# A change to a kernel

A Trainium2 kernel in raw Bass. Each change is traced through the code before it is run; then its result is given, and at the end why.

## The inputs

From the reference program:

~~~python
kernel_name = 'mk_xattn_ffn_d1_seqx_r8_70d7e3'
~~~

The reference program's inputs, by name, type and shape:

~~~text
x: float32 [128, 64, 128]
ctx_1024: float32 [128, 64, 128]
L0_xattn_W_diff: float32 [128, 128]
L0_xattn_b_diff: float32 [128]
L0_xattn_ln_g: float32 [128]
L0_xattn_ln_b: float32 [128]
L0_xattn_W1: float32 [512, 128]
L0_xattn_b1: float32 [512]
L0_xattn_W2: float32 [128, 512]
L0_xattn_b2: float32 [128]
L0_ffn_weight: float32 [128, 128]
L0_ffn_bias: float32 [128]
~~~

## The kernel

This version passes the check below.

~~~python
from contextlib import ExitStack
import concourse.bass as bass
from concourse import mybir
F32 = mybir.dt.float32
F32R = mybir.dt.float32r
BF16 = mybir.dt.bfloat16
F16 = mybir.dt.float16
F8 = mybir.dt.float8e4
ALU = mybir.AluOpType
ACT = mybir.ActivationFunctionType
AX = mybir.AxisListType
P = 128
LN_EPS = 1e-5
PROB_EPS = 1e-8
TANH_GAIN, TANH_SHIFT = 0.499, 0.5
E4M3FN_MAX = 448.0
E4M3_SAFE = 128.0
class Chunk:
    def __init__(self, half, odd, lag, chunks):
        self.n = 2 * half + (odd - lag)
        self.pair = half + (odd - lag) // 2
        self.buf = (odd - lag) % 2
        self.live = not isinstance(half, int) or 0 <= self.n < chunks
def wait(eng, sem, count):
    if isinstance(count, int) and count <= 0:
        return
    eng.wait_ge(sem, count)
def is_chunk(k, n):
    return isinstance(k.n, int) and k.n == n
def run_steps(eng, chunks, last_lag, step):
    for n in range(chunks + last_lag):
        step(lambda lag, n=n: Chunk(n // 2, n % 2, lag, chunks))
def xattn_ffn_kernel(nc, x, ctx_in, W_diff, b_diff, ln_g, ln_b, W1, b1, W2, b2, Wf, bf, out):
    B, S, D = x.shape
    HID = W1.shape[0]
    HB = HID // P
    assert D == P and 2 * S == P
    T = B * S // P
    G = 4
    C = G * D
    NC = T // G
    EPW = 256
    x_d = x.rearrange("b s d -> (b s) d").rearrange("(c t p) d -> c p t d", t=G, p=P)
    ctx_d = ctx_in.rearrange("b s d -> (b s) d").rearrange("(c t p) d -> c p t d", t=G, p=P)
    out_d = out.rearrange("b s d -> (b s) d").rearrange("(c t p) d -> c p t d", t=G, p=P)
    with ExitStack() as ctx:
        def sb(name, shape, dt=F32):
            return ctx.enter_context(nc.sbuf_tensor(name, shape, dt))
        def sem(name):
            return ctx.enter_context(nc.semaphore(name))
        bank = [ctx.enter_context(nc.psum_tensor(f"bank{i}", [P, 512], F32)) for i in range(8)]
        X = sb("X", [P, T * D])
        TQK = sb("TQK", [P, 2 * T * D])
        TQ = TQK[:, 0:T * D]
        TK = TQK[:, T * D:2 * T * D]
        F = sb("F", [P, T * D])
        PV = sb("PV", [P, T * (D + 1)])
        SUM = sb("SUM", [P, 2 * T])
        SUMQ, SUMK = SUM[:, 0:T], SUM[:, T:2 * T]
        NORM = sb("NORM", [P, 2 * T])
        RNORM = sb("RNORM", [P, 2 * T])
        GAINQ = sb("GAINQ", [P, T])
        GAINK = sb("GAINK", [P, T])
        HALFK = sb("HALFK", [P, T])
        SHIFT = sb("SHIFT", [P, T])
        NRATIO = sb("NRATIO", [P, T])
        LRATIO = sb("LRATIO", [P, T])
        VARF = NRATIO
        RSTDF = HALFK
        ident = sb("ident", [P, P])
        half_c = sb("half_c", [P, 1])
        pow_c = sb("pow_c", [P, 2 * G])
        eps_c = sb("eps_c", [P, 2 * G])
        WdT = sb("WdT", [P, D])
        W1h = sb("W1h", [P, HID], F32R)
        W1l = sb("W1l", [P, HID], F32R)
        b1c = sb("b1c", [P, HB])
        b1_raw = sb("b1_raw", [P, HB])
        W2T = sb("W2T", [P, HB * D])
        Wf8 = sb("Wf8", [P, D], F8)
        WfT = sb("WfT", [P, D], BF16)
        ident8 = sb("ident8", [P, P], F8)
        rows = sb("rows", [P, 5 * D])
        bd_r, b2_r, g_r, b_r, bf_r = (rows[:, i * D:(i + 1) * D] for i in range(5))
        Wf_raw = bd_r
        sel = sb("sel", [P, P], F32R)
        bd_hl = sb("bd_hl", [P, D], F32R)
        row_mean = sb("row_mean", [P, 1])
        g_col = sb("g_col", [P, 1])
        b_col = sb("b_col", [P, 1])
        LN_c = sb("LN_c", [P, 4 * C])
        ctx_c = LN_c[:, 0:2 * C]
        q_c = sb("q_c", [P, 2 * C])
        vT_c = sb("vT_c", [P, 2 * C])
        diff_c, dT_c = q_c, vT_c
        lT_c = sb("lT_c", [P, 2 * C])
        E_c = sb("E_c", [P, 2 * C])
        hTh = sb("hTh", [P, 2 * C], F32R)
        hTl = sb("hTl", [P, 2 * C], F32R)
        xstat = sb("xstat", [P, 2 * G * 6])
        xmv = sb("xmv", [P, 2 * G * 2])
        xgap = sb("xgap", [P, 2 * G])
        xvar = sb("xvar", [P, 2 * G])
        xrstd = sb("xrstd", [P, 2 * G])
        nrden = sb("nrden", [P, 2 * G])
        sso = sb("sso", [P, 2 * G])
        ovar = sb("ovar", [P, 2 * G])
        orstd = sb("orstd", [P, 2 * G])
        hid_c = TQ[:, 0:2 * HB * C]
        h_c = q_c
        xq_c = ctx_c[:, 0:C // 2].bitcast(F8)
        xqT_c = ctx_c[:, C:2 * C].bitcast(BF16)
        r16_c = LN_c[:, 2 * C:3 * C].bitcast(F16)
        Wd_raw = E_c[:, 0:D]
        W1_raw, W1u = LN_c[:, 2 * C:2 * C + HB * D], LN_c[:, 3 * C:3 * C + HID]
        W2_raw = lT_c[:, 0:HID]
        wq = [SUM[:, :], NORM[:, :], RNORM[:, :]]
        centre = E_c[:, D:2 * D]
        sel_raw = E_c[:, 2 * D:3 * D]
        VT_B, P_B = (bank[0], bank[7]), (bank[1], bank[2], bank[6])
        D_B, L_B, S_B, EP_B = bank[2], bank[3], (bank[4], bank[7]), ((bank[5], bank[6]), (bank[0], bank[1]))
        M1_B, M2_B, HT_B, XQ_B, FF_B = (bank[0], bank[1]), (bank[2], bank[3]), bank[4], bank[5], bank[6]
        def chunk(t, k, width=C):
            return t[:, bass.ds(k.n * width, width)] if not isinstance(k.n, int) else t[:, k.n * width:(k.n + 1) * width]
        def buf(t, k, width=C):
            return t[:, k.buf * width:(k.buf + 1) * width]
        def tile(t, k, i):
            return t[:, k.buf * C + i * D:k.buf * C + (i + 1) * D]
        def tanh_both(k):
            sides = TQK[:, :].rearrange("p (s c) -> p s c", s=2)
            at = k.n * C
            return sides[:, :, bass.ds(at, C)] if not isinstance(at, int) else sides[:, :, at:at + C]
        def ln_tile(side, k, i):
            at = (2 * k.buf + side) * C + i * D
            return LN_c[:, at:at + D]
        def tiles(ap):
            return ap.rearrange("p (t d) -> p t d", d=D)
        def per_tile(t, k, i=0, n=G):
            at = k.n * G + i
            return t[:, bass.ds(at, n)] if not isinstance(at, int) else t[:, at:at + n]
        def all_tile(t, k, i, width=D, stride=D):
            at = (k.n * G + i) * stride
            return t[:, bass.ds(at, width)] if not isinstance(at, int) else t[:, at:at + width]
        def over_tiles(row):
            return row.unsqueeze(1).broadcast_to([P, G, D])
        def over_features(col):
            return col.unsqueeze(2).broadcast_to([P, G, D])
        def pv_chunk(k):
            w = D + 1
            at = k.n * G * w
            ap = PV[:, bass.ds(at, G * w)] if not isinstance(at, int) else PV[:, at:at + G * w]
            return ap.rearrange("p (t w) -> p t w", w=w)[:, :, 0:D]
        wd_in, bd_in, rows_in, w_in, wf_in, consts = (
            sem("wd_in"), sem("bd_in"), sem("rows_in"), sem("w_in"), sem("wf_in"), sem("consts"))
        row_step, bd_ready, b1_ready = sem("row_step"), sem("bd_ready"), sem("b1_ready")
        br_in, sel_step, sel_ready, hl_step, bd_hl_ready = (
            sem("br_in"), sem("sel_step"), sem("sel_ready"), sem("hl_step"), sem("bd_hl_ready"))
        rows_ready, wd_ps, wd_sb, w_ps, w_sb = (
            sem("rows_ready"), sem("wd_ps"), sem("wd_sb"), sem("w_ps"), sem("w_sb"))
        b1_ps, w_done, wf_step, wf_q, wf_ps, wf_sb, e_zero = (
            sem("b1_ps"), sem("w_done"), sem("wf_step"), sem("wf_q"), sem("wf_ps"), sem("wf_sb"),
            sem("e_zero"))
        b2_added = [sem(f"b2_added{i}") for i in range(3)]
        bf_added = [sem(f"bf_added{i}") for i in range(3)]
        x_in = [sem(f"x_in{i}") for i in range(2)]
        ctx_sem = [sem(f"ctx_in{i}") for i in range(2)]
        x_bn, x_halves, x_terms = sem("x_bn"), sem("x_halves"), sem("x_terms")
        x_var, x_rstd, xb_ready = sem("x_var"), sem("x_rstd"), sem("xb_ready")
        q_ready, pb_ps, pq_ready = sem("q_ready"), sem("pb_ps"), sem("pq_ready")
        tanh_k, tanh_q = sem("tanh_k"), sem("tanh_q")
        vT_ps, vT_sb, P_ps, P_sb = sem("vT_ps"), sem("vT_sb"), sem("P_ps"), sem("P_sb")
        norm_step, halfk_ready, norms, lratio = sem("norm_step"), sem("halfk_ready"), sem("norms"), sem("lratio")
        kscaled = sem("kscaled")
        kpart, ln_ready, diff_ready, lr_ready = sem("kpart"), sem("ln_ready"), sem("diff_ready"), sem("lr_ready")
        dT_ps, dT_sb, lT_ps, lT_sb = sem("dT_ps"), sem("dT_sb"), sem("lT_ps"), sem("lT_sb")
        s_ps, e_ready, ep_ps, rden, f_ready = sem("s_ps"), sem("e_ready"), sem("ep_ps"), sem("rden"), sem("f_ready")
        fvar_ready, feps_ready = sem("fvar_ready"), sem("feps_ready")
        h_ready, hT_ps, hi_ready, lo_ready = sem("h_ready"), sem("hT_ps"), sem("hi_ready"), sem("lo_ready")
        m1_ps, gelu_ready, m2_ps, o_ready = sem("m1_ps"), sem("gelu_ready"), sem("m2_ps"), sem("o_ready")
        fln_ready, frstd, ovar_ready, oeps_ready, orstd_ready = (
            sem("fln_ready"), sem("frstd"), sem("ovar_ready"), sem("oeps_ready"), sem("orstd_ready"))
        xn_ready, x1_ready, x1_bn, x1_halves, x1_terms, x1_var, x1_rstd = (
            sem("xn_ready"), sem("x1_ready"), sem("x1_bn"), sem("x1_halves"), sem("x1_terms"), sem("x1_var"),
            sem("x1_rstd"))
        xq_ready, xqT_ps, xqT_sb, ff_ps, r16_ready, y_ready = (
            sem("xq_ready"), sem("xqT_ps"), sem("xqT_sb"), sem("ff_ps"), sem("r16_ready"), sem("y_ready"))
        stored = sem("stored")
        CONSTS = 8
        EARLY = NC - 2
        block = ctx.enter_context(nc.Block())
        @block.sync
        def _(sp):
            def load(k):
                wait(sp, tanh_k, k.n - 1)
                wait(sp, vT_ps, k.n - 1)
                sp.dma_start(tiles(buf(ctx_c, k)), ctx_d[k.n]).then_inc(ctx_sem[k.buf], 16)
                wait(sp, x_var, k.n - 1)
                sp.dma_start(tiles(chunk(X, k)), x_d[k.n]).then_inc(x_in[k.buf], 16)
            for n in range(2):
                load(Chunk(0, n, 0, NC))
            sp.dma_start(W1_raw.rearrange("p (j d) -> p j d", d=D),
                         W1.rearrange("(j p) d -> p j d", p=P)).then_inc(w_in, 16)
            sp.dma_start(W2_raw, W2).then_inc(w_in, 16)
            sp.dma_start(g_col[:, :], ln_g.unsqueeze(1), allow_slow_non_contiguous=True).then_inc(w_in, 16)
            sp.dma_start(b_col[:, :], ln_b.unsqueeze(1), allow_slow_non_contiguous=True).then_inc(w_in, 16)
            sp.dma_start(b1_raw[:, :], b1.rearrange("(j p) -> p j", p=P),
                         allow_slow_non_contiguous=True).then_inc(w_in, 16)
            for n in range(2, 4):
                load(Chunk(n // 2, n % 2, 0, NC))
            for row, vec in ((b2_r, b2), (g_r, ln_g), (bf_r, bf)):
                sp.dma_start(row, vec.unsqueeze(0).broadcast_to([P, D])).then_inc(rows_in, 16)
            for n in range(4, NC):
                load(Chunk(n // 2, n % 2, 0, NC))
            sp.wait_ge(bd_hl_ready, 1)
            sp.dma_start(Wf_raw, Wf).then_inc(wf_in, 16)
            def store(k):
                wait(sp, y_ready, k.n + 1)
                sp.dma_start(out_d[k.n], tiles(chunk(F, k))).then_inc(stored, 16)
            for n in range(NC):
                store(Chunk(n // 2, n % 2, 0, NC))
            sp.wait_ge(stored, 16 * NC)
        @block.gpsimd
        def _(pool):
            pool.memset(ident[:, :], 0.0).then_inc(consts, 1)
            pool.wait_ge(consts, 1)
            pool.affine_select(out=ident[:, :], in_=ident[:, :], compare_op=ALU.not_equal, fill=1.0,
                               base=0, pattern=[[-1, P]], channel_multiplier=1).then_inc(consts, 1)
            pool.memset(pow_c[:, :], -0.5).then_inc(consts, 1)
            pool.wait_ge(consts, 3)
            pool.tensor_scalar(centre, ident[:, :], -1.0 / D, None, ALU.add).then_inc(consts, 1)
            pool.memset(eps_c[:, :], LN_EPS).then_inc(consts, 1)
            pool.tensor_copy(ident8[:, :], ident[:, :], saturate=False).then_inc(consts, 1)
            pool.memset(half_c[:, :], TANH_SHIFT).then_inc(consts, 1)
            pool.memset(PV[:, :].rearrange("p (t w) -> p t w", w=D + 1)[:, :, D:D + 1], -1.0).then_inc(consts, 1)
            def phase1(at):
                k = at(0)
                if k.live:
                    pool.wait_ge(x_var, k.n + 1)
                    wait(pool, q_ready, k.n - 1)
                    pool.tensor_tensor(buf(xrstd, k, G), buf(xvar, k, G), pow_c[:, 0:G], ALU.pow).then_inc(x_rstd, 1)
                k = at(1)
                if k.live:
                    pool.wait_ge(q_ready, k.n + 1)
                    if is_chunk(k, 0):
                        pool.wait_ge(br_in, 16)
                    pool.tensor_tensor(tiles(chunk(X, k)), tiles(chunk(X, k)), over_tiles(b_r),
                                       ALU.add).then_inc(xb_ready, 1)
                if is_chunk(k, 2):
                    pool.wait_ge(w_ps, 1)
                    pool.wait_ge(sel_ready, 1)
                    pool.memset(E_c[:, :], 0.0).then_inc(e_zero, 1)
            run_steps(pool, NC, 1, phase1)
            def phase2(at):
                k = at(0)
                if k.live:
                    wait(pool, dT_ps, k.n - 1)
                    if is_chunk(k, EARLY):
                        pool.wait_ge(norms, 2)
                    pool.tensor_tensor(tiles(buf(diff_c, k)), tiles(chunk(TK, k)),
                                       over_features(per_tile(GAINK, k)), ALU.mult).then_inc(kscaled, 1)
                    pool.wait_ge(kscaled, k.n + 1)
                    pool.tensor_tensor(tiles(buf(diff_c, k)), tiles(buf(diff_c, k)),
                                       over_features(per_tile(SHIFT, k)), ALU.add).then_inc(kpart, 1)
            pool.wait_ge(norms, 1)
            run_steps(pool, NC, 0, phase2)
            n = [0]
            def link(ins):
                n[0] += 1
                ins.then_inc(wf_step, 1)
                pool.wait_ge(wf_step, n[0])
            pool.wait_ge(wf_in, 16)
            link(pool.tensor_scalar(wq[0], Wf_raw, E4M3FN_MAX, -E4M3FN_MAX, ALU.min, ALU.max))
            link(pool.tensor_scalar(wq[1], wq[0], E4M3_SAFE, -E4M3_SAFE, ALU.min, ALU.max))
            link(pool.tensor_copy(Wf8[:, :], wq[1], saturate=False))
            link(pool.tensor_copy(wq[1], Wf8[:, :]))
            link(pool.tensor_scalar(wq[2], wq[0], 0.5, None, ALU.mult))
            link(pool.tensor_copy(Wf8[:, :], wq[2], saturate=False))
            link(pool.tensor_copy(wq[2], Wf8[:, :]))
            link(pool.tensor_scalar(wq[2], wq[2], 2.0, None, ALU.mult))
            link(pool.tensor_tensor(wq[0], wq[0], wq[0], ALU.mult))
            link(pool.tensor_scalar(wq[0], wq[0], E4M3_SAFE * E4M3_SAFE, None, ALU.is_gt))
            link(pool.tensor_tensor(wq[2], wq[2], wq[1], ALU.subtract))
            link(pool.tensor_tensor(wq[2], wq[2], wq[0], ALU.mult))
            pool.tensor_tensor(wq[1], wq[1], wq[2], ALU.add).then_inc(wf_q, 1)
            def phase3(at):
                k = at(0)
                if k.live:
                    pool.wait_ge(h_ready, k.n + 1)
                    pool.dma_start(tiles(chunk(F, k)), over_tiles(b2_r), accum_op=ALU.add).then_inc(b2_added[k.n % 3], 16)
                k = at(2)
                if k.live:
                    pool.wait_ge(ovar_ready, k.n + 1)
                    wait(pool, xn_ready, k.n - 1)
                    pool.tensor_tensor(buf(ovar, k, G), buf(sso, k, G), eps_c[:, 0:G], ALU.add).then_inc(oeps_ready, 1)
                    pool.wait_ge(oeps_ready, k.n + 1)
                    pool.tensor_tensor(buf(orstd, k, G), buf(ovar, k, G), pow_c[:, 0:G], ALU.pow).then_inc(orstd_ready, 1)
                k = at(4)
                if k.live:
                    pool.wait_ge(xq_ready, k.n + 1)
                    pool.dma_start(tiles(chunk(F, k)), over_tiles(bf_r), accum_op=ALU.add).then_inc(bf_added[k.n % 3], 16)
                k = at(3)
                if k.live:
                    pool.wait_ge(x1_var, k.n + 1)
                    wait(pool, xq_ready, k.n - 1)
                    pool.tensor_tensor(buf(xrstd, k, G), buf(xvar, k, G), pow_c[:, 0:G], ALU.pow).then_inc(x1_rstd, 1)
            late = slice(EARLY * G, NC * G)
            pool.wait_ge(fvar_ready, NC)
            pool.tensor_tensor(VARF[:, late], VARF[:, late], eps_c[:, :], ALU.add).then_inc(feps_ready, 1)
            pool.wait_ge(feps_ready, 1)
            pool.tensor_tensor(RSTDF[:, late], VARF[:, late], pow_c[:, :], ALU.pow).then_inc(frstd, 1)
            pool.wait_ge(rows_ready, 1)
            run_steps(pool, NC, 4, phase3)
        @block.scalar
        def _(act):
            act.dma_start(Wd_raw, W_diff).then_inc(wd_in, 16)
            act.dma_start(bd_r, b_diff.unsqueeze(0).broadcast_to([P, D])).then_inc(bd_in, 16)
            act.dma_start(b_r, ln_b.unsqueeze(0).broadcast_to([P, D])).then_inc(br_in, 16)
            act.wait_ge(wd_ps, 1)
            act.activation(WdT[:, :], bank[6][:, 0:D], ACT.Copy).then_inc(wd_sb, 1)
            def phase1(at):
                k = at(0)
                if k.live:
                    act.wait_ge(ctx_sem[k.buf], 16 * (k.pair + 1))
                    for i in range(G):
                        last = act.activation(all_tile(TK, k, i), tile(ctx_c, k, i), ACT.Tanh,
                                              accum_out=per_tile(SUMK, k, i, 1))
                    last.then_inc(tanh_k, 1)
                    act.wait_ge(vT_ps, k.n + 1)
                    wait(act, P_ps, k.n - 1)
                    act.activation(buf(vT_c, k), VT_B[k.buf][:, :], ACT.Copy).then_inc(vT_sb, 1)
                k = at(1)
                if k.live:
                    act.wait_ge(P_ps, k.n + 1)
                    if is_chunk(k, 0):
                        act.wait_ge(consts, CONSTS)
                    act.activation(pv_chunk(k), tiles(P_B[k.n % 3][:, :]), ACT.Copy).then_inc(P_sb, 1)
                k = at(2)
                if k.live:
                    act.wait_ge(q_ready, k.n + 1)
                    for i in range(G):
                        last = act.activation(all_tile(TQ, k, i), all_tile(F, k, i), ACT.Tanh,
                                              accum_out=per_tile(SUMQ, k, i, 1))
                    last.then_inc(tanh_q, 1)
                if is_chunk(k, 0):
                    act.wait_ge(w_ps, 1)
                    act.wait_ge(w_in, 16 * 5)
                    act.activation(W1u, bank[3][:, :], ACT.Copy)
                    act.activation(W1h[:, :], bank[3][:, :], ACT.Identity, scale=g_col[:, 0:1])
                    act.activation(W2T[:, :], bank[4][:, :], ACT.Copy).then_inc(w_sb, 1)
            run_steps(act, NC, 2, phase1)
            act.preload_act_table_set("natural_log_exp_and_others")
            def upper_half(h):
                act.wait_ge(hT_ps, h.n + 1)
                wait(act, m1_ps, HB * (h.n - 1))
                act.activation(buf(hTh, h), HT_B[:, :], ACT.Copy).then_inc(hi_ready, 1)
            def phase2(at):
                k = at(0)
                if k.live:
                    wait(act, lr_ready, k.n - 1)
                    wait(act, lT_ps, k.n - 1)
                    act.activation(LN_c[:, k.buf * 2 * C:(k.buf + 1) * 2 * C].rearrange("p (s c) -> p s c", s=2),
                                   tanh_both(k), ACT.Ln, bias=half_c[:, 0:1], scale=TANH_GAIN).then_inc(ln_ready, 1)
                if is_chunk(k, 0):
                    act.wait_ge(norms, 2)
                    act.activation(LRATIO[:, :], NRATIO[:, :], ACT.Ln).then_inc(lratio, 1)
                k = at(2)
                if k.live:
                    act.wait_ge(s_ps, k.n + 1)
                    wait(act, ep_ps, k.n - 1)
                    for h in range(2):
                        rows_h = slice(h * S, (h + 1) * S)
                        last = act.activation(tiles(buf(E_c, k))[rows_h, :, rows_h],
                                              tiles(S_B[k.buf][:, :])[rows_h, :, rows_h],
                                              ACT.Exp, scale=-float(D) ** -0.5)
                    last.then_inc(e_ready, 1)
                if is_chunk(k, NC - 1):
                    act.preload_act_table_set("gelu_and_others")
                k = at(1)
                if k.live:
                    wait(act, s_ps, k.n - 1)
                    act.wait_ge(dT_ps, k.n + 1)
                    act.activation(buf(dT_c, k), D_B[:, :], ACT.Copy).then_inc(dT_sb, 1)
                    act.wait_ge(lT_ps, k.n + 1)
                    act.activation(buf(lT_c, k), L_B[:, :], ACT.Copy).then_inc(lT_sb, 1)
                k = at(3)
                if is_chunk(k, NC - 2):
                    upper_half(Chunk(0, 0, 0, NC))
                if k.live:
                    act.wait_ge(f_ready, k.n + 1)
                    for i in range(G):
                        last = act.activation(all_tile(TK, k, i), all_tile(F, k, i), ACT.Square,
                                              scale=float(D) ** -0.5, accum_out=per_tile(VARF, k, i, 1))
                    last.then_inc(fvar_ready, 1)
                if is_chunk(k, EARLY - 1):
                    cols = slice(0, EARLY * G)
                    act.wait_ge(fvar_ready, EARLY)
                    act.activation(VARF[:, cols], VARF[:, cols], ACT.Ln, bias=eps_c[:, 0:1]).then_inc(fln_ready, 1)
                    act.wait_ge(fln_ready, 1)
                    act.activation(RSTDF[:, cols], VARF[:, cols], ACT.Exp, scale=-0.5).then_inc(frstd, 1)
            act.wait_ge(w_done, 1)
            act.wait_ge(b1_ready, 1)
            act.wait_ge(e_zero, 1)
            run_steps(act, NC, 3, phase2)
            def phase3(at):
                h, m, o, q = at(0), at(1), at(2), at(5)
                def gelu(j):
                    if m.live:
                        act.wait_ge(m1_ps, HB * m.n + (j + 1))
                        if j == 0:
                            wait(act, m2_ps, m.n - 1)
                        act.activation(buf(hid_c, m, HB * C)[:, j * C:(j + 1) * C], M1_B[j % 2][:, :], ACT.Gelu,
                                       bias=b1c[:, j:j + 1]).then_inc(gelu_ready, 1)
                gelu(0)
                gelu(1)
                if is_chunk(m, 0):
                    act.wait_ge(wf_ps, 1)
                    act.activation(WfT[:, :], bank[7][:, 0:D], ACT.Copy).then_inc(wf_sb, 1)
                if h.live and not is_chunk(h, 0):
                    upper_half(h)
                if o.live:
                    act.wait_ge(o_ready, o.n + 1)
                    wait(act, oeps_ready, o.n - 1)
                    for i in range(G):
                        last = act.activation(all_tile(TK, o, i), all_tile(F, o, i), ACT.Square,
                                              scale=float(D) ** -0.5,
                                              accum_out=sso[:, o.buf * G + i:o.buf * G + i + 1])
                    last.then_inc(ovar_ready, 1)
                gelu(2)
                gelu(3)
                if q.live:
                    act.wait_ge(xqT_ps, q.n + 1)
                    wait(act, ff_ps, q.n - 1)
                    act.activation(buf(xqT_c, q), XQ_B[:, :], ACT.Copy).then_inc(xqT_sb, 1)
                    act.wait_ge(ff_ps, q.n + 1)
                    wait(act, y_ready, q.n - 1)
                    act.activation(buf(r16_c, q), FF_B[:, :], ACT.Copy).then_inc(r16_ready, 1)
            run_steps(act, NC, 5, phase3)
        @block.vector
        def _(dve):
            def centre_row(row, steps_before):
                n = steps_before
                dve.tensor_reduce(row_mean[:, :], row, AX.X, ALU.add).then_inc(row_step, 1)
                dve.wait_ge(row_step, n + 1)
                dve.tensor_scalar(row_mean[:, :], row_mean[:, :], 1.0 / D, None, ALU.mult).then_inc(row_step, 1)
                dve.wait_ge(row_step, n + 2)
                return dve.tensor_scalar(row, row, row_mean[:, :], None, ALU.subtract)
            def split_row(row, hl, steps_before):
                n = steps_before
                dve.tensor_copy(hl, row).then_inc(hl_step, 1)
                dve.wait_ge(hl_step, n + 1)
                low = hl[S:P, :]
                return dve.tensor_tensor(low, row[S:P, :], low.bitcast(F32), ALU.subtract)
            dve.memset(sel_raw, 0.0).then_inc(sel_step, 1)
            dve.wait_ge(sel_step, 1)
            dve.memset(sel_raw[0:1, :], 1.0)
            dve.memset(sel_raw[S:S + 1, :], 1.0).then_inc(sel_step, 1)
            dve.wait_ge(sel_step, 2)
            dve.tensor_copy(sel[:, :], sel_raw).then_inc(sel_ready, 1)
            dve.wait_ge(bd_in, 16)
            centre_row(bd_r, 0).then_inc(bd_ready, 1)
            dve.wait_ge(bd_ready, 1)
            split_row(bd_r, bd_hl[:, :], 0).then_inc(bd_hl_ready, 1)
            def stats_terms(k, taken, halves):
                st = xstat[:, k.buf * G * 6:(k.buf + 1) * G * 6].rearrange("p (t s) -> p t s", s=6)
                mv = xmv[:, k.buf * G * 2:(k.buf + 1) * G * 2].rearrange("p (t s) -> p t s", s=2)
                gap = buf(xgap, k, G)
                dve.wait_ge(taken, k.n + 1)
                dve.tensor_tensor(mv, st[:, :, 1:3], st[:, :, 4:6], ALU.add)
                dve.tensor_tensor(gap, st[:, :, 1], st[:, :, 4], ALU.subtract).then_inc(halves, 1)
            def stats_halves(k, halves, terms):
                mv = xmv[:, k.buf * G * 2:(k.buf + 1) * G * 2].rearrange("p (t s) -> p t s", s=2)
                gap = buf(xgap, k, G)
                dve.wait_ge(halves, k.n + 1)
                dve.scalar_tensor_tensor(out=gap, in0=gap, scalar=0.25, in1=gap, op0=ALU.mult, op1=ALU.mult)
                dve.tensor_scalar(mv[:, :, 1], mv[:, :, 1], 1.0 / D, LN_EPS, ALU.mult, ALU.add)
                dve.tensor_scalar(mv[:, :, 0], mv[:, :, 0], 0.5, None, ALU.mult).then_inc(terms, 1)
            def stats_var(k, terms, done):
                mv = xmv[:, k.buf * G * 2:(k.buf + 1) * G * 2].rearrange("p (t s) -> p t s", s=2)
                dve.wait_ge(terms, k.n + 1)
                dve.tensor_tensor(buf(xvar, k, G), buf(xgap, k, G), mv[:, :, 1], ALU.add).then_inc(done, 1)
            def take_norms(first, end, part):
                cols, n = slice(first * G, end * G), 2 * part
                sums, norm, rnorm = (t[:, :].rearrange("p (s t) -> p s t", s=2)[:, :, cols] for t in (SUM, NORM, RNORM))
                dve.wait_ge(tanh_k, end)
                dve.wait_ge(tanh_q, end)
                dve.tensor_scalar(norm, sums, TANH_GAIN, TANH_SHIFT * D + PROB_EPS,
                                  ALU.mult, ALU.add).then_inc(norm_step, 1)
                dve.wait_ge(norm_step, n + 1)
                dve.reciprocal(rnorm, norm).then_inc(norm_step, 1)
                dve.wait_ge(norm_step, n + 2)
                dve.tensor_scalar(HALFK[:, cols], rnorm[:, 1], TANH_SHIFT, None, ALU.mult).then_inc(halfk_ready, 1)
                dve.tensor_scalar(GAINK[:, cols], rnorm[:, 1], -TANH_GAIN, None, ALU.mult)
                dve.tensor_scalar(GAINQ[:, cols], rnorm[:, 0], TANH_GAIN, None, ALU.mult)
                dve.tensor_tensor(NRATIO[:, cols], norm[:, 1], rnorm[:, 0], ALU.mult)
                dve.wait_ge(halfk_ready, part + 1)
                dve.scalar_tensor_tensor(out=SHIFT[:, cols], in0=rnorm[:, 0], scalar=TANH_SHIFT, in1=HALFK[:, cols],
                                         op0=ALU.mult, op1=ALU.subtract).then_inc(norms, 1)
                dve.wait_ge(norms, part + 1)
            def phase1(at):
                s, q, r = at(0), at(1), at(3)
                if s.live:
                    dve.wait_ge(x_in[s.buf], 16 * (s.pair + 1))
                    for i in range(G):
                        last = dve.bn_stats(xstat[:, (s.buf * G + i) * 6:(s.buf * G + i + 1) * 6], all_tile(X, s, i))
                    last.then_inc(x_bn, 1)
                if r.live:
                    dve.wait_ge(tanh_q, r.n + 1)
                    dve.wait_ge(pb_ps, r.n + 1)
                    dve.tensor_tensor(chunk(F, r), P_B[r.n % 3][:, :], chunk(F, r), ALU.add).then_inc(pq_ready, 1)
                if is_chunk(q, NC - 1):
                    dve.wait_ge(w_sb, 1)
                    dve.scalar_tensor_tensor(out=W1l[:, :], in0=bank[3][:, :], scalar=g_col[:, 0:1],
                                             in1=W1h[:, :].bitcast(F32), op0=ALU.mult,
                                             op1=ALU.subtract).then_inc(w_done, 1)
                if s.live:
                    wait(dve, q_ready, s.n - 1)
                    stats_terms(s, x_bn, x_halves)
                    stats_halves(s, x_halves, x_terms)
                    stats_var(s, x_terms, x_var)
                if q.live:
                    dve.wait_ge(x_rstd, q.n + 1)
                    for i in range(G):
                        m = (q.buf * G + i) * 2
                        last = dve.tensor_scalar(all_tile(F, q, i), all_tile(X, q, i), xmv[:, m:m + 1],
                                                 xrstd[:, q.buf * G + i:q.buf * G + i + 1], ALU.subtract, ALU.mult)
                    last.then_inc(q_ready, 1)
                if is_chunk(r, EARLY - 1):
                    take_norms(0, EARLY, 0)
                    dve.wait_ge(b1_ps, 1)
                    dve.tensor_tensor(b1c[:, :], bank[5][:, 0:HB], b1_raw[:, :], ALU.add).then_inc(b1_ready, 1)
            run_steps(dve, NC, 3, phase1)
            take_norms(EARLY, NC, 1)
            def take_h(h):
                wait(dve, hT_ps, h.n - 1)
                dve.tensor_tensor(tiles(buf(h_c, h)), tiles(chunk(F, h)), over_features(per_tile(RSTDF, h)),
                                  ALU.mult).then_inc(h_ready, 1)
            def phase2(at):
                k = at(0)
                if k.live:
                    dve.wait_ge(kpart, k.n + 1)
                    for i in range(G):
                        last = dve.scalar_tensor_tensor(out=tile(diff_c, k, i), in0=all_tile(TQ, k, i),
                                                        scalar=per_tile(GAINQ, k, i, 1),
                                                        in1=tile(diff_c, k, i), op0=ALU.mult, op1=ALU.add)
                    last.then_inc(diff_ready, 1)
                    dve.wait_ge(ln_ready, k.n + 1)
                    if is_chunk(k, 0):
                        dve.wait_ge(lratio, 1)
                    for i in range(G):
                        last = dve.scalar_tensor_tensor(out=ln_tile(1, k, i), in0=ln_tile(0, k, i),
                                                        scalar=per_tile(LRATIO, k, i, 1), in1=ln_tile(1, k, i),
                                                        op0=ALU.add, op1=ALU.subtract)
                    last.then_inc(lr_ready, 1)
                k = at(2)
                if k.live:
                    dve.wait_ge(ep_ps, k.n + 1)
                    for hb in range(2):
                        o = k.buf * G + 2 * hb
                        last = dve.reciprocal(nrden[:, o:o + 2],
                                              EP_B[k.buf][hb][:, :].rearrange("p (t w) -> p t w", w=EPW)[:, :, D])
                    last.then_inc(rden, 1)
                    dve.wait_ge(rden, k.n + 1)
                    for i in range(G):
                        ep = EP_B[k.buf][i // 2][:, (i % 2) * EPW:(i % 2) * EPW + D]
                        last = dve.scalar_tensor_tensor(out=all_tile(F, k, i), in0=ep,
                                                        scalar=nrden[:, k.buf * G + i:k.buf * G + i + 1],
                                                        in1=all_tile(F, k, i), op0=ALU.mult, op1=ALU.add)
                    last.then_inc(f_ready, 1)
                if is_chunk(k, NC - 2):
                    dve.wait_ge(frstd, 1)
                    take_h(Chunk(0, 0, 0, NC))
                    dve.wait_ge(rows_in, 16 * 3)
                    centre_row(b2_r, 2).then_inc(rows_ready, 1)
            dve.wait_ge(pq_ready, NC)
            run_steps(dve, NC, 2, phase2)
            def output(o):
                if o.live:
                    dve.wait_ge(m2_ps, o.n + 1)
                    dve.wait_ge(b2_added[o.n % 3], 16 * (o.n // 3 + 1))
                    dve.tensor_tensor(chunk(F, o), M2_B[o.buf][:, :], chunk(F, o), ALU.add).then_inc(o_ready, 1)
            def residual(x1):
                if x1.live:
                    dve.wait_ge(orstd_ready, x1.n + 1)
                    for i in range(G):
                        last = dve.scalar_tensor_tensor(out=all_tile(F, x1, i), in0=all_tile(F, x1, i),
                                                        scalar=orstd[:, x1.buf * G + i:x1.buf * G + i + 1],
                                                        in1=g_r, op0=ALU.mult, op1=ALU.mult)
                    last.then_inc(xn_ready, 1)
                    dve.wait_ge(xn_ready, x1.n + 1)
                    dve.tensor_tensor(chunk(F, x1), chunk(X, x1), chunk(F, x1), ALU.add).then_inc(x1_ready, 1)
            def result(y):
                if y.live:
                    dve.wait_ge(r16_ready, y.n + 1)
                    dve.wait_ge(bf_added[y.n % 3], 16 * (y.n // 3 + 1))
                    dve.tensor_tensor(chunk(F, y), buf(r16_c, y), chunk(F, y), ALU.add).then_inc(y_ready, 1)
            def phase3(at):
                h, mlp, o, x1, q, y = at(0), at(1), at(2), at(3), at(4), at(6)
                if is_chunk(h, 2):
                    dve.wait_ge(frstd, 2)
                if h.live and not is_chunk(h, 0):
                    take_h(h)
                if mlp.live:
                    output(o)
                    residual(x1)
                else:
                    residual(x1)
                    output(o)
                if q.live:
                    wait(dve, xqT_ps, q.n - 1)
                    dve.wait_ge(x1_rstd, q.n + 1)
                if x1.live:
                    dve.wait_ge(x1_ready, x1.n + 1)
                    for i in range(G):
                        at_i = x1.buf * G + i
                        last = dve.bn_stats(xstat[:, at_i * 6:at_i * 6 + 6], all_tile(F, x1, i))
                    last.then_inc(x1_bn, 1)
                if q.live:
                    for i in range(G):
                        m = (q.buf * G + i) * 2
                        last = dve.tensor_scalar(tile(xq_c, q, i), all_tile(F, q, i), xmv[:, m:m + 1],
                                                 xrstd[:, q.buf * G + i:q.buf * G + i + 1],
                                                 ALU.subtract, ALU.mult, saturate=False)
                    last.then_inc(xq_ready, 1)
                if x1.live:
                    wait(dve, x1_rstd, x1.n - 1)
                    stats_terms(x1, x1_bn, x1_halves)
                if h.live:
                    dve.wait_ge(hi_ready, h.n + 1)
                    dve.tensor_tensor(buf(hTl, h), HT_B[:, :], buf(hTh, h).bitcast(F32),
                                      ALU.subtract).then_inc(lo_ready, 1)
                if x1.live:
                    stats_halves(x1, x1_halves, x1_terms)
                    stats_var(x1, x1_terms, x1_var)
                result(y)
            dve.wait_ge(xb_ready, NC)
            run_steps(dve, NC, 6, phase3)
        @block.tensor
        def _(pe):
            pe.wait_ge(consts, CONSTS)
            pe.wait_ge(wd_in, 16)
            pe.matmul(bank[6][:, 0:D], Wd_raw, centre, start=True, stop=True).then_inc(wd_ps, 1)
            def phase1(at):
                k = at(0)
                if k.live:
                    pe.wait_ge(ctx_sem[k.buf], 16 * (k.pair + 1))
                    wait(pe, vT_sb, k.n - 1)
                    for i in range(G):
                        last = pe.transpose(VT_B[k.buf][:, i * D:(i + 1) * D], tile(ctx_c, k, i), ident[:, :])
                    last.then_inc(vT_ps, 1)
                k = at(1)
                if k.live:
                    if is_chunk(k, 0):
                        pe.wait_ge(wd_sb, 1)
                    pe.wait_ge(vT_sb, k.n + 1)
                    wait(pe, pq_ready, k.n - 2)
                    for i in range(G):
                        last = pe.matmul(P_B[k.n % 3][:, i * D:(i + 1) * D], tile(vT_c, k, i), WdT[:, :],
                                         start=(i == 0), stop=False, skip_group_check=True)
                    last.then_inc(P_ps, 1)
                k = at(2)
                if k.live:
                    if is_chunk(k, 0):
                        pe.wait_ge(bd_hl_ready, 1)
                        pe.wait_ge(sel_ready, 1)
                    pe.wait_ge(P_sb, k.n + 1)
                    pe.matmul(P_B[k.n % 3][:, :], sel[:, :], over_tiles(bd_hl[:, :]), start=False, stop=True,
                              skip_group_check=True).then_inc(pb_ps, 1)
                k = at(1)
                if is_chunk(k, 1):
                    pe.wait_ge(w_in, 16 * 5)
                    for j in range(HB):
                        pe.transpose(bank[3][:, j * D:(j + 1) * D], W1_raw[:, j * D:(j + 1) * D], ident[:, :])
                        last = pe.matmul(bank[4][:, j * D:(j + 1) * D], W2_raw[:, j * D:(j + 1) * D], centre,
                                         start=True, stop=True)
                    last.then_inc(w_ps, 1)
            run_steps(pe, NC, 2, phase1)
            pe.wait_ge(w_sb, 1)
            for j in range(HB):
                last = pe.matmul(bank[5][:, j:j + 1], W1u[:, j * D:(j + 1) * D], b_col[:, :], start=True, stop=True)
            last.then_inc(b1_ps, 1)
            def phase2(at):
                k = at(2)
                if k.live:
                    pe.wait_ge(e_ready, k.n + 1)
                    wait(pe, f_ready, k.n - 1)
                    for i in range(G):
                        o = (i % 2) * EPW
                        last = pe.matmul(EP_B[k.buf][i // 2][:, o:o + D + 1], tile(E_c, k, i),
                                         all_tile(PV, k, i, D + 1, D + 1), start=True, stop=True)
                    last.then_inc(ep_ps, 1)
                k = at(1)
                if k.live:
                    pe.wait_ge(dT_sb, k.n + 1)
                    pe.wait_ge(lT_sb, k.n + 1)
                    wait(pe, e_ready, k.n - 1)
                    for i in range(G):
                        last = pe.matmul(S_B[k.buf][:, i * D:(i + 1) * D], tile(lT_c, k, i), tile(dT_c, k, i),
                                         start=True, stop=True)
                    last.then_inc(s_ps, 1)
                k = at(0)
                if k.live:
                    pe.wait_ge(diff_ready, k.n + 1)
                    wait(pe, dT_sb, k.n)
                    for i in range(G):
                        last = pe.transpose(D_B[:, i * D:(i + 1) * D], tile(diff_c, k, i), ident[:, :])
                    last.then_inc(dT_ps, 1)
                    pe.wait_ge(lr_ready, k.n + 1)
                    wait(pe, lT_sb, k.n)
                    for i in range(G):
                        last = pe.transpose(L_B[:, i * D:(i + 1) * D], ln_tile(1, k, i), ident[:, :])
                    last.then_inc(lT_ps, 1)
            pe.wait_ge(pq_ready, NC)
            pe.wait_ge(w_done, 1)
            run_steps(pe, NC, 2, phase2)
            def phase3(at):
                h, m, q = at(0), at(1), at(5)
                def mlp1(j):
                    if m.live:
                        if is_chunk(m, 0) and j == 0:
                            pe.wait_ge(f_ready, NC)
                        if j == 0:
                            pe.wait_ge(hi_ready, m.n + 1)
                            pe.wait_ge(lo_ready, m.n + 1)
                        wait(pe, gelu_ready, HB * m.n + (j - 1))
                        ps = M1_B[j % 2][:, :]
                        w_hi, w_lo = W1h[:, j * P:(j + 1) * P], W1l[:, j * P:(j + 1) * P]
                        pe.matmul(ps, w_hi, buf(hTh, m), start=True, stop=False)
                        pe.matmul(ps, w_hi, buf(hTl, m), start=False, stop=False)
                        pe.matmul(ps, w_lo, buf(hTh, m), start=False, stop=True).then_inc(m1_ps, 1)
                def mlp2(j):
                    if m.live:
                        if j == 0:
                            wait(pe, o_ready, m.n - 1)
                        pe.wait_ge(gelu_ready, HB * m.n + (j + 1))
                        for i in range(G):
                            last = pe.matmul(M2_B[m.buf][:, i * D:(i + 1) * D],
                                             buf(hid_c, m, HB * C)[:, j * C + i * D:j * C + (i + 1) * D],
                                             W2T[:, j * D:(j + 1) * D], start=(j == 0 and i == 0), stop=(j == HB - 1),
                                             skip_group_check=True)
                        if j == HB - 1:
                            last.then_inc(m2_ps, 1)
                mlp1(0)
                mlp1(1)
                if is_chunk(m, 0):
                    pe.wait_ge(wf_q, 1)
                    pe.transpose(bank[7][:, 0:D], wq[1], ident[:, :]).then_inc(wf_ps, 1)
                if q.live:
                    pe.wait_ge(xq_ready, q.n + 1)
                    wait(pe, xqT_sb, q.n)
                if h.live:
                    pe.wait_ge(h_ready, h.n + 1)
                    wait(pe, lo_ready, h.n)
                    wait(pe, hi_ready, h.n)
                    for i in range(G):
                        last = pe.transpose(HT_B[:, i * D:(i + 1) * D], tile(h_c, h, i), ident[:, :])
                    last.then_inc(hT_ps, 1)
                if q.live:
                    for i in range(G):
                        last = pe.matmul(XQ_B[:, i * D:(i + 1) * D], tile(xq_c, q, i), ident8[:, :],
                                         start=True, stop=True)
                    last.then_inc(xqT_ps, 1)
                mlp2(0)
                mlp1(2)
                mlp2(1)
                mlp1(3)
                mlp2(2)
                mlp2(3)
                if q.live:
                    if is_chunk(q, 0):
                        pe.wait_ge(wf_sb, 1)
                    pe.wait_ge(xqT_sb, q.n + 1)
                    wait(pe, r16_ready, q.n)
                    for i in range(G):
                        last = pe.matmul(FF_B[:, i * D:(i + 1) * D], tile(xqT_c, q, i), WfT[:, :],
                                         start=True, stop=True)
                    last.then_inc(ff_ps, 1)
            pe.wait_ge(e_ready, NC)
            run_steps(pe, NC, 5, phase3)
_INS = ['x', 'ctx_1024', 'L0_xattn_W_diff', 'L0_xattn_b_diff', 'L0_xattn_ln_g', 'L0_xattn_ln_b', 'L0_xattn_W1',
        'L0_xattn_b1', 'L0_xattn_W2', 'L0_xattn_b2', 'L0_ffn_weight', 'L0_ffn_bias']
def kernel(**inputs):
    import numpy as _np
    import concourse.bacc as _bacc
    from concourse import mybir as _mybir
    from concourse.bass_utils import run_bass_kernel_spmd as _run
    nc = _bacc.Bacc("TRN2", target_bir_lowering=False, num_devices=1)
    arrays, args = {}, []
    for name in _INS:
        a = _np.ascontiguousarray(inputs[name])
        arrays[f"in_{name}_dram"] = a
        args.append(nc.dram_tensor(f"in_{name}_dram", a.shape, _mybir.dt.from_np(a.dtype), kind="ExternalInput").ap())
    shape = arrays["in_x_dram"].shape
    args.append(nc.dram_tensor("out_0_dram", shape, _mybir.dt.float32, kind="ExternalOutput").ap())
    xattn_ffn_kernel(nc, *args)
    r = _run(nc, [arrays], core_ids=[0])
    return r.results[0]["out_0_dram"]
~~~

## The check

Each version is built for the chip and then run in the instruction-level simulator with its race detector on. The run must end, and the outputs must be finite and agree with the reference within bounds. A version can fail by a data race, a semaphore race, a deadlock, NaN or inf, wrong values, a read of memory that it has not written, or a refusal by the build. The simulator fills memory that was never written with NaN and refuses most reads of bytes that still belong to an earlier tile.

## Change 1, to the kernel above

~~~diff
--- before.py
+++ after.py
@@ -184,8 +184,9 @@
             sem("x1_rstd"))
         xq_ready, xqT_ps, xqT_sb, ff_ps, r16_ready, y_ready = (
             sem("xq_ready"), sem("xqT_ps"), sem("xqT_sb"), sem("ff_ps"), sem("r16_ready"), sem("y_ready"))
-        stored = sem("stored")
+        stored, w1u_sb, wt_sb = sem("stored"), sem("w1u_sb"), sem("wt_sb")
         CONSTS = 8
+        W_AT = 6
         EARLY = NC - 2
         block = ctx.enter_context(nc.Block())
         @block.sync
@@ -196,21 +197,21 @@
                 sp.dma_start(tiles(buf(ctx_c, k)), ctx_d[k.n]).then_inc(ctx_sem[k.buf], 16)
                 wait(sp, x_var, k.n - 1)
                 sp.dma_start(tiles(chunk(X, k)), x_d[k.n]).then_inc(x_in[k.buf], 16)
-            for n in range(2):
-                load(Chunk(0, n, 0, NC))
+            for n in range(5):
+                load(Chunk(n // 2, n % 2, 0, NC))
             sp.dma_start(W1_raw.rearrange("p (j d) -> p j d", d=D),
                          W1.rearrange("(j p) d -> p j d", p=P)).then_inc(w_in, 16)
+            load(Chunk(2, 1, 0, NC))
             sp.dma_start(W2_raw, W2).then_inc(w_in, 16)
+            load(Chunk(3, 0, 0, NC))
             sp.dma_start(g_col[:, :], ln_g.unsqueeze(1), allow_slow_non_contiguous=True).then_inc(w_in, 16)
             sp.dma_start(b_col[:, :], ln_b.unsqueeze(1), allow_slow_non_contiguous=True).then_inc(w_in, 16)
             sp.dma_start(b1_raw[:, :], b1.rearrange("(j p) -> p j", p=P),
                          allow_slow_non_contiguous=True).then_inc(w_in, 16)
-            for n in range(2, 4):
+            for n in range(7, NC):
                 load(Chunk(n // 2, n % 2, 0, NC))
             for row, vec in ((b2_r, b2), (g_r, ln_g), (bf_r, bf)):
                 sp.dma_start(row, vec.unsqueeze(0).broadcast_to([P, D])).then_inc(rows_in, 16)
-            for n in range(4, NC):
-                load(Chunk(n // 2, n % 2, 0, NC))
             sp.wait_ge(bd_hl_ready, 1)
             sp.dma_start(Wf_raw, Wf).then_inc(wf_in, 16)
             def store(k):
@@ -245,7 +246,7 @@
                         pool.wait_ge(br_in, 16)
                     pool.tensor_tensor(tiles(chunk(X, k)), tiles(chunk(X, k)), over_tiles(b_r),
                                        ALU.add).then_inc(xb_ready, 1)
-                if is_chunk(k, 2):
+                if is_chunk(k, W_AT + 2):
                     pool.wait_ge(w_ps, 1)
                     pool.wait_ge(sel_ready, 1)
                     pool.memset(E_c[:, :], 0.0).then_inc(e_zero, 1)
@@ -341,12 +342,10 @@
                         last = act.activation(all_tile(TQ, k, i), all_tile(F, k, i), ACT.Tanh,
                                               accum_out=per_tile(SUMQ, k, i, 1))
                     last.then_inc(tanh_q, 1)
-                if is_chunk(k, 0):
-                    act.wait_ge(w_ps, 1)
+                if is_chunk(k, W_AT + 2):
+                    act.wait_ge(w1u_sb, 1)
                     act.wait_ge(w_in, 16 * 5)
-                    act.activation(W1u, bank[3][:, :], ACT.Copy)
-                    act.activation(W1h[:, :], bank[3][:, :], ACT.Identity, scale=g_col[:, 0:1])
-                    act.activation(W2T[:, :], bank[4][:, :], ACT.Copy).then_inc(w_sb, 1)
+                    act.activation(W1h[:, :], W1u, ACT.Identity, scale=g_col[:, 0:1]).then_inc(w_sb, 1)
             run_steps(act, NC, 2, phase1)
             act.preload_act_table_set("natural_log_exp_and_others")
             def upper_half(h):
@@ -507,6 +506,11 @@
                     dve.wait_ge(tanh_q, r.n + 1)
                     dve.wait_ge(pb_ps, r.n + 1)
                     dve.tensor_tensor(chunk(F, r), P_B[r.n % 3][:, :], chunk(F, r), ALU.add).then_inc(pq_ready, 1)
+                if is_chunk(r, W_AT):
+                    dve.wait_ge(w_ps, 1)
+                    dve.tensor_copy(W1u, bank[3][:, :]).then_inc(w1u_sb, 1)
+                if is_chunk(r, W_AT + 1):
+                    dve.tensor_copy(W2T[:, :], bank[4][:, :]).then_inc(wt_sb, 1)
                 if is_chunk(q, NC - 1):
                     dve.wait_ge(w_sb, 1)
                     dve.scalar_tensor_tensor(out=W1l[:, :], in0=bank[3][:, :], scalar=g_col[:, 0:1],
@@ -665,8 +669,7 @@
                     pe.wait_ge(P_sb, k.n + 1)
                     pe.matmul(P_B[k.n % 3][:, :], sel[:, :], over_tiles(bd_hl[:, :]), start=False, stop=True,
                               skip_group_check=True).then_inc(pb_ps, 1)
-                k = at(1)
-                if is_chunk(k, 1):
+                if is_chunk(k, W_AT):
                     pe.wait_ge(w_in, 16 * 5)
                     for j in range(HB):
                         pe.transpose(bank[3][:, j * D:(j + 1) * D], W1_raw[:, j * D:(j + 1) * D], ident[:, :])
@@ -674,7 +677,7 @@
                                          start=True, stop=True)
                     last.then_inc(w_ps, 1)
             run_steps(pe, NC, 2, phase1)
-            pe.wait_ge(w_sb, 1)
+            pe.wait_ge(wt_sb, 1)
             for j in range(HB):
                 last = pe.matmul(bank[5][:, j:j + 1], W1u[:, j * D:(j + 1) * D], b_col[:, :], start=True, stop=True)
             last.then_inc(b1_ps, 1)
~~~

### Trace

1. The diff, in order.
- New semaphores `w1u_sb`, `wt_sb`; constant `W_AT = 6`.
- SP queue: loads 0..4, W1, load 5, W2, load 6, `g_col`/`b_col`/`b1_raw`, loads 7..NC-1, then the three rows.
- Pool: the `E_c` memset moves from chunk 2 to chunk 8 at lag 1.
- Act: the three weight activations shrink to one, `W1h` from `W1u`, at chunk 8 of lag 2; the `w_ps` wait goes.
- DVE: `W1u` from bank 3 at r=6, `W2T` from bank 4 at r=7 (lag 3).
- PE: weight transposes and matmuls into banks 3 and 4 move to lag-2 chunk 6; the b1 matmuls wait for `wt_sb`.

2. Is there a chunk 8? `tensor_scalar(wq[0], Wf_raw, ...)` puts `SUM`, [P, 2T], against [P, 128], so T=64 and NC=16. `hid_c` and `W1u` agree with HB=4, C=512, HID=512. Pool lag 1 reaches k.n=8 at step 9 of 0..16; Act lag 2 at step 10 of 0..17; DVE lag 3 reaches r=6 and 7 at steps 9 and 10 of 0..18; PE reaches 6 at step 8. Every guarded block is issued exactly once, so no increment vanishes.

3. SP loads. The list is 0,1,2,3,4,5,6,7..15, each once. `load(k)` waits for `tanh_k`, `vT_ps` and `x_var` at k-1. Chunk 4 needs 3 of each before W1 is issued, and chunk 6 needs 5 before `g_col`. Could a producer of those counts need W1? Act, PE and DVE reach a weight wait only at step 8 or later, when these counts are at least 7. The early chunks therefore drain without `w_in`. PE step 8 first waits `ctx_sem[0]` for 80, which needs load 8 (waits at 7), issued after all five weight DMAs. No circle there.

4. Shared DMA counts. Loads k and k+2 share a semaphore, but load k+2 is issued after `tanh_k`, `vT_ps` and `x_var` reach k+1, so both waiters on `ctx_sem` and the waiter on `x_in` have passed. `w_in` gets 5 increments of 16 and is only waited at 80. `rows_in` gets three and is waited at 48. The Trainium skill's DMA page warns that partial counts mislead; each wait here is for the full total.

5. Landing zones. `W1_raw` is `LN_c[2C:3C]`, `W1u` is `LN_c[3C:4C]`, while `ctx_c` is `LN_c[0:2C]`: disjoint. `W2_raw` is `lT_c`, unused in phase 1. Act first overwrites `LN_c` and `lT_c` in phase 2, after `b1_ready`. That follows `b1_ps`, which follows PE's reads of all three regions. The longer life of the raw weights is covered.

6. PE step 8 in detail. After the chunk-6 bias matmul into bank 1 it waits `w_in` 80 and writes banks 3 and 4. Phase 1 otherwise uses banks 0, 7, 1, 2 and 6. Could the `start=True` of these matmuls clear an open `P_B` group? The PSUM page of the Trainium skill limits that clear to the written bank, so banks 1, 2 and 6 keep their bits. `centre` is still intact: Pool's memset of `E_c` waits `w_ps`.

7. Pool step 9. Before its memset it has issued `x_rstd` for chunk 9 and the chunk-8 add. It waits for `w_ps`, from PE step 8. That step needs at most `vT_sb` 8, `P_sb` 7 and `pq_ready` 5, all from Act and DVE steps at or before 7, and load 8. None needs Pool past step 9. `sel_ready` covers the `sel_raw` reader, and Act's `e_zero` wait precedes its writes to `E_c`.

8. DVE step 9. It issues `pq_ready` 7, then waits `w_ps` and copies bank 3 to `W1u`. Does PE need this DVE step first? `pq_ready` 7 is needed only at PE chunk 9 (step 10), and w_ps comes at step 8. The copy is a PSUM to SBUF fp32 copy of [P, 512], a legal DVE read and exact. Step 10 copies bank 4 to `W2T`; the `w_ps` wait of step 9 already stands on this in-order queue.

9. Act step 10. It waits `w1u_sb` 1 from DVE step 9 and `w_in` 80, then writes `W1h` in F32R from `W1u` scaled by `g_col`. DVE step 9 needs `tanh_q` 7 (Act step 8), `x_rstd` 9 and load 9, whose waits stand at 8. None depends on Act step 10. Without `w_ps`, Act no longer touches a PSUM weight bank, so that removed wait protected nothing remaining.

10. `W1l` at DVE step 16 (q=15). It waits `w_sb`, then computes bank 3 times g minus `W1h`. Bank 3 still holds the transpose, since the next writer is `L_B` in PE phase 2, after `w_done`. `W1h` came from an identical fp32 value, so the high/low split is unchanged. `g_col` reaches DVE through Act's `w_in` wait.

11. b1. PE waits `wt_sb` rather than `w_sb` and reads `W1u`. Is the `W1u` copy finished by then? It precedes the `W2T` copy on DVE, a strict FIFO by the Trainium skill's tensor page, and the increment belongs to the later copy. The loops ending in `last.then_inc` carry the same sense. `wt_sb` also orders bank 4's DVE read before `S_B[0]` is written, and `W2T` before phase 3. `W1h` and `W1l` reach PE through `w_done`.

12. End of phase 1. DVE step 16 waits `b1_ps`; PE must finish step 17 first, needing `P_sb` 16 and earlier, `pq_ready` 13 (DVE step 15), and `wt_sb` (step 10). Act gives `P_sb` 16 at its step 16, after `q_ready` 14 for the previous step. The cycle does not close. `b1_raw` is ordered through PE's `w_in` wait.

13. Late rows. `g_r`, `b2_r` and `bf_r` are used after DVE's wait for 48, with `rows_ready` for Pool. Two more semaphores are added, and no SBUF tensor is.

14. Weighing. The riskiest new access is PE's b1 read of `W1u`, now written by DVE; `pe.wait_ge(wt_sb, 1)` after the later DVE copy closes it. The new cross waits all point to earlier steps. No fault remains, and the forecast is a pass.

Verdict before the run: it passes the check (chance of passing: 92 in 100).

### Result

The version passed the check. It also gave the right result on a Trainium2 chip.

## Why change 1 passed

A near version failed with a data race:

~~~text
PsumBankConflict: PSUM bank conflict (core 0): Activation READ(bank3) and the earlier DVE READ(bank3) both use PSUM bank 3, partitions 0-31, and nothing orders them: the earlier instruction is DVE instruction #143 and engine Activation is only synchronized with DVE instructions through #137.
Prior Instruction I-1666 : DVE TensorCopy wait:S[w_ps]>=1 out=[dt.float32@LN_c_set+1536:[[2048, 128], [1, 512]]] in=[dt.float32@bank3_set:[[512, 128], [1, 512]]] 
[cut]
~~~

From that version to this one:

~~~diff
--- before.py
+++ after.py
@@ -185,5 +185,5 @@
         xq_ready, xqT_ps, xqT_sb, ff_ps, r16_ready, y_ready = (
             sem("xq_ready"), sem("xqT_ps"), sem("xqT_sb"), sem("ff_ps"), sem("r16_ready"), sem("y_ready"))
-        stored, wt_sb = sem("stored"), sem("wt_sb")
+        stored, w1u_sb, wt_sb = sem("stored"), sem("w1u_sb"), sem("wt_sb")
         CONSTS = 8
         W_AT = 6
@@ -343,8 +343,8 @@
                                               accum_out=per_tile(SUMQ, k, i, 1))
                     last.then_inc(tanh_q, 1)
-                if is_chunk(k, W_AT + 1):
-                    act.wait_ge(w_ps, 1)
+                if is_chunk(k, W_AT + 2):
+                    act.wait_ge(w1u_sb, 1)
                     act.wait_ge(w_in, 16 * 5)
-                    act.activation(W1h[:, :], bank[3][:, :], ACT.Identity, scale=g_col[:, 0:1]).then_inc(w_sb, 1)
+                    act.activation(W1h[:, :], W1u, ACT.Identity, scale=g_col[:, 0:1]).then_inc(w_sb, 1)
             run_steps(act, NC, 2, phase1)
             act.preload_act_table_set("natural_log_exp_and_others")
@@ -509,5 +509,5 @@
                 if is_chunk(r, W_AT):
                     dve.wait_ge(w_ps, 1)
-                    dve.tensor_copy(W1u, bank[3][:, :])
+                    dve.tensor_copy(W1u, bank[3][:, :]).then_inc(w1u_sb, 1)
                 if is_chunk(r, W_AT + 1):
                     dve.tensor_copy(W2T[:, :], bank[4][:, :]).then_inc(wt_sb, 1)
~~~

The easiest place to break was PSUM bank 3, which two engines read in the near version once PE raises `w_ps`. In the near version DVE issued `dve.tensor_copy(W1u, bank[3][:, :])` with no increment. Act, after `act.wait_ge(w_ps, 1)` and `act.wait_ge(w_in, 16 * 5)`, issued the `W1h` activation with `bank[3][:, :]` as input. Both stood at step 9 (r=6 at lag 3, k=7 at lag 2), and the one `w_ps` released both. The message names this pair: Act READ(bank3) against the earlier DVE READ(bank3), DVE #143, with Act synchronized only through #137.

The deciding rule is in the message and in the PSUM page of the Trainium skill: two engines on one bank and quadrant must be ordered, even for two reads.

This version keeps it in two ways. Act reads `W1u` in SBUF, so it never touches bank 3 in phase 1. `act.wait_ge(w1u_sb, 1)` orders that read after the DVE copy, whose increment is new. The remaining readers of the weights in bank 3 are both DVE, the copy and the later `W1l` operation; `L_B` is written only after `w_done`. In the kernel before the change Act did both early reads of bank 3, and `w_sb` preceded DVE's read.

The trace in hindsight. Steps 8 to 10 decided it: the DVE copy after `w_ps`, Act reading `W1u` after `w1u_sb`, and bank 3 kept until `w_done`. Step 9 notes that Act "no longer touches a PSUM weight bank", but no step states that two reads of one bank by different engines conflict, and step 14 ranks the b1 read of `W1u` as riskiest instead. Step 11 rests the finished `W1u` copy on a FIFO queue and the increment of the later copy; the race detector accepted it and the chip result was right. The acyclic waits of steps 3, 7 and 12 recount correctly, and the run ended.

To carry over. When evacuation of a PSUM bank is moved to another engine, list every remaining reader of that bank by engine and check that a semaphore orders each cross-engine pair, reads against reads included.
